# A change to a kernel

A Trainium2 kernel in raw Bass. Each change is traced through the code before it is run; then its result is given, and at the end why.

## The inputs

From the reference program:

~~~python
kernel_name = 'mk_decoder_postln_d1_seqx_r4_e786a2'
~~~

The reference program's inputs, by name, type and shape:

~~~text
x: float32 [16, 256, 256]
ctx_1024: float32 [16, 256, 256]
L0_attn_qkv_w: float32 [768, 256]
L0_attn_qkv_b: float32 [768]
L0_attn_proj_w: float32 [256, 256]
L0_attn_proj_b: float32 [256]
L0_xattn_Wq: float32 [256, 256]
L0_xattn_bq: float32 [256]
L0_xattn_Wk: float32 [256, 256]
L0_xattn_bk: float32 [256]
L0_xattn_Wv: float32 [256, 256]
L0_xattn_bv: float32 [256]
L0_ffn_gate_w: float32 [16, 256]
L0_ffn_w_gate_up: float32 [16, 256, 256]
L0_ffn_w_down: float32 [16, 128, 256]
L0_ffn_shared_w_gate: float32 [704, 256]
L0_ffn_shared_w_up: float32 [704, 256]
L0_ffn_shared_w_down: float32 [256, 704]
L0_ffn_shared_gate_w: float32 [1, 256]
~~~

## The kernel

This version passes the check below. Parts that the changes do not touch are left out, as marked.

~~~python
from contextlib import ExitStack
import numpy as np
import concourse.bass as bass
from concourse import mybir
P = 128
ALU = mybir.AluOpType
ACT = mybir.ActivationFunctionType
AX = mybir.AxisListType
F32 = mybir.dt.float32
F32R = mybir.dt.float32r
I32 = mybir.dt.int32
NB = 16
N = 256
# ... lines 14 to 18 left out
TILES = NB * TT
# ... lines 20 to 26 left out
E = 16
NR = E + 2
BLOCKS = 2 * NB * N // P + E - 1
# ... lines 30 to 33 left out
class Step:
    def __init__(self, turn, c, unroll=2):
        self.turn, self.c, self.unroll, self.static = turn, c, unroll, isinstance(turn, int)
        self.n = unroll * turn + c
        self.par = c % 2
    def __add__(self, k):
        return Step(self.turn, self.c + k, self.unroll)
    def __sub__(self, k):
        return Step(self.turn, self.c - k, self.unroll)
    def least(self, k):
        return not self.static or self.n >= k
    def inside(self):
        return not self.static or 0 <= self.n < NB
class Pipeline:
# ... lines 48 to 50 left out
    def use(self, step, name):
        mine = [u for u in self.users if u[1] == self.bank[name]]
        at = [u[0] for u in mine].index(name) + 1
        upto = step.n if step.static else self.loop0
        before = sum(0 <= i + u[2] < self.count for i in range(self.first, upto) for u in mine)
        if step.static:
            return before + sum(0 <= step.n + u[2] < self.count for u in mine[:at])
        return 2 * len(mine) * step.turn + (before + (step.c - self.loop0) * len(mine) + at)
    def steps(self, eng, body, shorter=0):
        loop1 = self.loop1 - shorter
        for i in range(self.first, self.loop0):
            body(Step(0, i))
        with eng.Fori(0, (loop1 - self.loop0) // 2) as j:
            body(Step(j, self.loop0))
            body(Step(j, self.loop0 + 1))
        for i in range(loop1, self.last + 1):
            body(Step(0, i))
# ... lines 68 to 72 left out
def apart(eng, met):
    eng.sem_inc(met, 1)
def self_attention(nc, a, heads_dram, stacks_dram, ident, expert_rows):
# ... lines 76 to 78 left out
    with ExitStack() as ctx:
# ... lines 80 to 150 left out
        def _(sp):
# ... lines 152 to 159 left out
            sp.dma_start(expert_rows.rearrange("(k p) d -> p k d", p=P),
                         no_rows[:].unsqueeze(1).broadcast_to([P, BLOCKS, D])).then_inc(rows_cleared, 16)
            def step(i):
                p, s, t, x = i + 1, i, i - 1, i - 2
                if (p + 1).inside():
                    if p.least(1):
                        sp.wait_ge(x_lo, p.n)
                    sp.dma_start(xT[(p + 1).par][:], xT_dram[:, :, bass.ds((p + 1).n * N, N)]).then_inc(xT_in[(p + 1).par], 16)
# ... lines 168 to 171 left out
                if x.inside():
                    sp.wait_ge(o_read, GROUPS * x.n + GROUPS)
                    sp.dma_start(heads_out[:, :, bass.ds(x.n * N, N)], o_sb[x.par][:]).then_inc(o_out[x.par], 16)
                if p.inside():
# ... lines 176 to 183 left out
                    if p.static and p.n < 2:
# ... lines 185 to 357 left out
        def _(dve):
# ... lines 359 to 369 left out
            dve.tensor_tensor(w_qkv[:, 1], w_raw[:], w_qkv[:, 0].bitcast(F32), ALU.subtract).then_inc(weights_lo, 1)
            def rotate(out, src, tile):
# ... lines 372 to 374 left out
                dve.tensor_tensor(o[:, :, :, 0:HD // 2], s[:, :, :, HD // 2:HD], w[:, :, :, 0:HD // 2], ALU.mult)
                return dve.tensor_tensor(o[:, :, :, HD // 2:HD], s[:, :, :, 0:HD // 2], w[:, :, :, HD // 2:HD], ALU.mult)
            def times_cos(out, src, tile):
                return dve.tensor_tensor(out.rearrange("p (q h d) -> p q h d", q=2, d=HD),
                                         src.rearrange("p (q h d) -> p q h d", q=2, d=HD),
                                         cos_t[:, tile].unsqueeze(2).broadcast_to([P, 2, H, HD]), ALU.mult)
# ... lines 381 to 383 left out
            for tile in range(TT):
# ... lines 385 to 387 left out
                dve.tensor_tensor(roped_b[:, tile], roped_b[:, tile], t2[:, 0], ALU.add).then_inc(bias_step, 1)
# ... lines 389 to 392 left out
            def lo_of(i, name, hl, hi_done, b):
                dve.wait_ge(hi_done, b.n + 1)
                bank = fetch(i, name)
                dve.tensor_tensor(hl[:, 1], bank.rearrange("p (c t) -> p c t", c=KC), hl[:, 0].bitcast(F32),
                                  ALU.subtract).then_inc(read[BANK[name]], 1)
# ... lines 398 to 403 left out
            def step(i):
                p, s, t, x = i + 1, i, i - 1, i - 2
                for n in range(H):
# ... lines 407 to 420 left out
                    if n == 3 and p.inside():
# ... lines 422 to 424 left out
                        dve.tensor_tensor(v_st[:], bank.rearrange("p (t d) -> p t d", t=TT),
                                          v_b[:].unsqueeze(1).broadcast_to([P, TT, D]), ALU.add).then_inc(read[BANK["V"]], 1)
# ... lines 427 to 432 left out
        def _(pool):
# ... lines 434 to 440 left out
            def step(i):
                p, s, t, x = i + 1, i, i - 1, i - 2
                if p.inside():
                    pool.wait_ge(x_hi, p.n + 1)
                    pool.tensor_tensor(x_hl[:, 1], xT[p.par][:], x_hl[:, 0].bitcast(F32), ALU.subtract).then_inc(x_lo, 1)
                if s.inside():
# ... lines 447 to 449 left out
                    if s.static and s.n < 2:
                        pool.wait_ge(zeroed, 2)
                    apart(pool, met_pool)
                    pool.tensor_copy(v_aug[s.par][:, :, :, 0:HD],
                                     v_st.rearrange("p t (h d) -> p t h d", d=HD)).then_inc(v_aug_done, 1)
                if p.inside():
                    for tile in range(TT):
                        pool.wait_ge(read[BANK[f"QK{tile}"]], use(i, f"QK{tile}"))
                        pool.tensor_tensor(t1[:, tile], t1[:, tile], t2[:, tile], ALU.add).then_inc(rope_b, 1)
                        pool.wait_ge(rope_b, TT * p.n + tile + 1)
                        if p.static and p.n == 0:
                            pool.wait_ge(bias_step, 2 * tile + 2)
                        pool.tensor_tensor(t1[:, tile], t1[:, tile], roped_b[:, tile], ALU.add).then_inc(roped, 1)
            pipe.steps(pool, step)
def cross_attention(nc, a, heads_dram, x2_all, x2T_hl, logits, ident):
# ... lines 465 to 468 left out
    with ExitStack() as ctx:
# ... lines 470 to 494 left out
        stats = sb("stats", [2, TT, 6])
        mv = sb("mv", [2, TT, 2])
        var_e = sb("var_e", [2, TT])
        rstd = sb("rstd", [2, TT])
# ... lines 499 to 516 left out
        met_dve = sem("c_met_dve")
# ... lines 518 to 529 left out
        stats_done = [sem(f"stats_done{w}") for w in range(2)]
        mv_done = [sem(f"mv_done{w}") for w in range(2)]
        var_done = [sem(f"var_done{w}") for w in range(2)]
        rstd_done = [sem(f"rstd_done{w}") for w in range(2)]
# ... lines 534 to 555 left out
        def one(ap, b, how):
            return ap[bass.ds(b.n, 1)].rearrange(how)
        block = ctx.enter_context(nc.Block())
        @block.sync
        def _(sp):
# ... lines 561 to 564 left out
            def load(b):
# ... lines 566 to 572 left out
                sp.dma_start(cT[b.par][:], cT_dram[:, :, bass.ds(b.n * N, N)]).then_inc(cT_in[b.par], 16)
                sp.dma_start(xr[b.par][:], one(x_dram, b, "o p t d -> p (o t) d")).then_inc(xr_in[b.par], 16)
            def step(i):
                b = i - 1
                if i.static and i.n == 0:
# ... lines 578 to 580 left out
                if b.inside():
                    sp.wait_ge(x2_done, TT * b.n + TT)
                    sp.dma_start(x2_all[:, bass.ds(b.n * TT, TT), :], x2[:]).then_inc(x2_out, 16)
                    sp.wait_ge(read[bank["X2T"]], use(i, "X2T"))
                    for part in range(2):
                        sp.dma_start(x2T_hl[part].rearrange("(c p) t -> p c t", p=P)[:, :, bass.ds(b.n * N, N)],
# ... lines 587 to 721 left out
        def _(dve):
            dve.memset(minus_half[:], -0.5).then_inc(consts, 1)
            dve.wait_ge(tables_in, 4 * 16)
            dve.tensor_scalar(xq_b[:], xq_b[:], float(D) ** -0.5, None, ALU.mult).then_inc(consts, 1)
            for n, (_, dst, raw) in enumerate(staged):
                dve.wait_ge(weights_hi, n + 1)
                dve.tensor_tensor(dst[:, 1], raw, dst[:, 0].bitcast(F32), ALU.subtract).then_inc(weights_lo, 1)
# ... lines 729 to 731 left out
            def lo_of(i, name, hl, hi_done, b):
                dve.wait_ge(hi_done, b.n + 1)
                out = fetch(i, name)
                dve.tensor_tensor(hl[:, 1], out.rearrange("p (c t) -> p c t", c=KC), hl[:, 0].bitcast(F32),
                                  ALU.subtract).then_inc(read[bank[name]], 1)
            def norm_stats(which, v, b):
                for q in range(TT):
                    last = dve.bn_stats(stats[:, which, q, :], v[:, q, :])
                last.then_inc(stats_done[which], 1)
                dve.wait_ge(stats_done[which], b.n + 1)
                apart(dve, met_dve)
                for q in range(TT):
                    last = dve.bn_aggr(mv[:, which, q, :], stats[:, which, q, :])
                last.then_inc(mv_done[which], 1)
            def norm_apply(which, v, b, done):
                dve.wait_ge(rstd_done[which], b.n + 1)
                dve.wait_ge(mv_done[which], b.n + 1)
                for q in range(TT):
                    dve.tensor_scalar(v[:, q, :], v[:, q, :], mv[:, which, q, 0:1], rstd[:, which, q:q + 1],
                                      ALU.subtract, ALU.mult).then_inc(done, 1)
            def heads_normed(b):
# ... lines 753 to 757 left out
                for t in range(TT):
                    last = dve.tensor_tensor(att[:, t].rearrange("p (d w) -> p d w", w=HD), heads[b.par][:, t, 0:HD, :],
                                             rec[:, t].unsqueeze(1).broadcast_to([P, HD, HD]), ALU.mult)
                last.then_inc(att_done, 1)
            def step(i):
                s, b, r = i, i - 1, i - 2
                if i.static and i.n == 0:
# ... lines 765 to 767 left out
                if r.inside():
                    dve.tensor_copy(logits[:, bass.ds(r.n * TT, TT), :],
# ... lines 770 to 775 left out
                if s.inside():
                    dve.wait_ge(xb_done, s.n + 1)
                    dve.tensor_tensor(x1[s.par][:], fetch(i, "PJ").rearrange("p (t d) -> p t d", t=TT), xb[:],
                                      ALU.add).then_inc(read[bank["PJ"]], 1)
# ... lines 780 to 788 left out
                if b.inside():
# ... lines 790 to 793 left out
                    for q in range(TT):
                        last = dve.scalar_tensor_tensor(out=x2[:, q, :], in0=out[:, q * D:(q + 1) * D],
                                                        scalar=rec2[:, q:q + 1], in1=x1[b.par][:, q, :],
                                                        op0=ALU.mult, op1=ALU.add)
# ... lines 798 to 800 left out
                if s.inside():
                    lo_of(i, "X1T", x1_hl, x1_hi, s)
                    dve.tensor_tensor(xv[:], fetch(i, "XV").rearrange("p (t d) -> p t d", t=TT),
                                      xv_b[:].unsqueeze(1).broadcast_to([P, TT, D]), ALU.add).then_inc(read[bank["XV"]], 1)
# ... lines 805 to 808 left out
                if s.inside():
# ... lines 810 to 812 left out
                    dve.tensor_tensor(xq_hl[:, 1], xq_f[:], xq_hl[:, 0].bitcast(F32), ALU.subtract).then_inc(xq_lo, 1)
# ... lines 814 to 817 left out
        def _(pool):
            def norm_root(which, b):
                pool.wait_ge(mv_done[which], b.n + 1)
                if b.least(1):
                    pool.wait_ge(x2_done if which else x1_done, TT * b.n)
                apart(pool, met_pool)
                pool.tensor_scalar(var_e[:, which], mv[:, which, :, 1], EPS, None, ALU.add).then_inc(var_done[which], 1)
                pool.wait_ge(var_done[which], b.n + 1)
                pool.tensor_tensor(rstd[:, which], var_e[:, which], minus_half[:], ALU.pow).then_inc(rstd_done[which], 1)
            def step(i):
                s, b = i, i - 1
                if s.inside():
                    pool.wait_ge(c_hi, s.n + 1)
                    pool.tensor_tensor(c_hl[:, 1], cT[s.par][:], c_hl[:, 0].bitcast(F32), ALU.subtract).then_inc(c_lo, 1)
# ... lines 832 to 834 left out
                    pool.tensor_tensor(xb[:], xr[s.par][:], pj_b[:].unsqueeze(1).broadcast_to([P, TT, D]), ALU.add).then_inc(xb_done, 1)
# ... lines 836 to 838 left out
                if s.inside():
                    pool.wait_ge(xk_hi, s.n + 1)
                    pool.tensor_tensor(xk_hl[:, 1], xk_f[:], xk_hl[:, 0].bitcast(F32), ALU.subtract).then_inc(xk_lo, 1)
# ... lines 842 to 844 left out
def routing(nc, a, logits, w_gu, w_dn, w_sgu, w_sdn, pos, block_expert, w_top, w_shared):
    RAWS = 2
    with ExitStack() as ctx:
# ... lines 848 to 854 left out
        blocks = sb("blocks", [BLOCKS])
        top1 = sb("top1", [TILES])
        top2 = sb("top2", [TILES])
        first = sb("first", [TILES])
        hit = sb("hit", [TILES, E])
        rest = sb("rest", [TILES, E])
        one1 = sb("one1", [TILES, E])
        one2 = sb("one2", [TILES, E])
        both = sb("both", [TILES, E])
        upto = [sb(f"upto{p}", [TILES, E]) for p in range(2)]
        rows = sb("rows", [TILES, E])
# ... lines 866 to 868 left out
        before = sb("before", [BLOCKS, E])
        ended = sb("ended", [BLOCKS])
        gap = sb("gap", [TILES])
        gap_exp = sb("gap_exp", [TILES])
        gate_exp = sb("gate_exp", [TILES])
        raw = [sb(f"raw{p}", [FC * D]) for p in range(RAWS)]
        ps_before = ctx.enter_context(nc.psum_tensor("ps_before", [P, TILES, E], F32))
        ps_total = ctx.enter_context(nc.psum_tensor("ps_total", [P, TILES, E], F32))
# ... lines 877 to 921 left out
        def _(pool):
            pool.memset(ones[:], 1.0).then_inc(ones_set, 1)
            for n in range(len(pieces)):
                pool.wait_ge(raw_hi, n + 1)
                pool.tensor_tensor(pieces[n][1](1), view(n), pieces[n][1](0).bitcast(F32), ALU.subtract).then_inc(raw_lo, 1)
# ... lines 927 to 934 left out
        def _(dve):
            def each(v):
                return v[:].unsqueeze(2).broadcast_to([P, TILES, E])
            expert_logits = logits[:, :, 0:E]
            fall = falling[:].unsqueeze(1).broadcast_to([P, TILES, E])
            dve.wait_ge(consts_in, 3 * 16)
            dve.tensor_reduce(top1[:], expert_logits, AX.X, ALU.max).then_inc(routed, 1)
            dve.wait_ge(routed, 1)
            dve.tensor_tensor(hit[:], expert_logits, each(top1), ALU.is_equal).then_inc(routed, 1)
            dve.wait_ge(routed, 2)
            dve.tensor_tensor(hit[:], hit[:], fall, ALU.mult).then_inc(routed, 1)
            dve.wait_ge(routed, 3)
            dve.tensor_reduce(first[:], hit[:], AX.X, ALU.max).then_inc(routed, 1)
            dve.wait_ge(routed, 4)
            dve.tensor_tensor(one1[:], fall, each(first), ALU.is_equal).then_inc(routed, 1)
            dve.wait_ge(routed, 5)
            dve.scalar_tensor_tensor(out=rest[:], in0=one1[:], scalar=-3.0e38, in1=expert_logits, op0=ALU.mult,
                                     op1=ALU.add).then_inc(routed, 1)
            dve.wait_ge(routed, 6)
            dve.tensor_reduce(top2[:], rest[:], AX.X, ALU.max).then_inc(routed, 1)
            dve.wait_ge(routed, 7)
            dve.tensor_tensor(gap[:], top2[:], top1[:], ALU.subtract).then_inc(gap_ready, 1)
            dve.tensor_tensor(hit[:], rest[:], each(top2), ALU.is_equal).then_inc(routed, 1)
            dve.wait_ge(routed, 8)
            dve.tensor_tensor(hit[:], hit[:], fall, ALU.mult).then_inc(routed, 1)
            dve.wait_ge(routed, 9)
            dve.tensor_reduce(first[:], hit[:], AX.X, ALU.max).then_inc(routed, 1)
            dve.wait_ge(routed, 10)
            dve.tensor_tensor(one2[:], fall, each(first), ALU.is_equal).then_inc(routed, 1)
            dve.wait_ge(routed, 11)
            dve.tensor_tensor(both[:], one1[:], one2[:], ALU.add).then_inc(both_ready, 1)
            dve.wait_ge(exps_done, 2)
            dve.tensor_scalar(top1[:], gap_exp[:], 1.0, None, ALU.add).then_inc(routed, 1)
            dve.tensor_scalar(top2[:], gate_exp[:], 1.0, None, ALU.add).then_inc(routed, 1)
            dve.wait_ge(routed, 13)
            dve.reciprocal(w_top[:, 0], top1[:]).then_inc(routed, 1)
            dve.reciprocal(w_shared[:], top2[:]).then_inc(routed, 1)
            dve.wait_ge(routed, 15)
            dve.tensor_tensor(w_top[:, 1], w_top[:, 0], gap_exp[:], ALU.mult).then_inc(routed, 1)
            dve.wait_ge(counted, 2)
            dve.tensor_copy(upto[0][:], ps_total[:, :, :]).then_inc(routed, 1)
            dve.wait_ge(routed, 17)
            dve.tensor_tensor(rows[:], ps_before[:, :, :], upto[0][:], ALU.subtract).then_inc(routed, 1)
            at, n, step = 0, 18, 1
            while step < TILES:
                dve.tensor_copy(upto[1 - at][:, 0:step], upto[at][:, 0:step])
                dve.tensor_tensor(upto[1 - at][:, step:], upto[at][:, step:], upto[at][:, 0:TILES - step],
                                  ALU.add).then_inc(routed, 1)
                at, n, step = 1 - at, n + 1, 2 * step
                dve.wait_ge(routed, n)
            dve.tensor_tensor(rows[:], rows[:], upto[at][:], ALU.add).then_inc(routed, 1)
            dve.tensor_copy(count_i[:], upto[at][:, TILES - 1]).then_inc(routed, 1)
            n += 2
            dve.wait_ge(routed, n)
            dve.tensor_scalar(count_i[:], count_i[:], P - 1, None, ALU.add).then_inc(routed, 1)
            dve.wait_ge(routed, n + 1)
            dve.tensor_scalar(count_i[:], count_i[:], LOG_P, None, ALU.logical_shift_right).then_inc(routed, 1)
            dve.wait_ge(routed, n + 2)
            dve.tensor_copy(room[:], count_i[:]).then_inc(routed, 1)
            dve.wait_ge(routed, n + 3)
            dve.tensor_copy(end[0][:], room[:]).then_inc(routed, 1)
            n += 4
            dve.wait_ge(routed, n)
            at, step = 0, 1
            while step < E:
                dve.tensor_copy(end[1 - at][:, 0:step], end[at][:, 0:step])
                dve.tensor_tensor(end[1 - at][:, step:], end[at][:, step:], end[at][:, 0:E - step], ALU.add).then_inc(routed, 1)
                at, n, step = 1 - at, n + 1, 2 * step
                dve.wait_ge(routed, n)
            dve.tensor_tensor(before[:], end[at][:].unsqueeze(1).broadcast_to([P, BLOCKS, E]),
                              blocks[:].unsqueeze(2).broadcast_to([P, BLOCKS, E]), ALU.is_le).then_inc(routed, 1)
            dve.tensor_tensor(room[:], end[at][:], room[:], ALU.subtract).then_inc(routed, 1)
            dve.wait_ge(routed, n + 2)
            dve.tensor_reduce(ended[:], before[:], AX.X, ALU.add).then_inc(routed, 1)
            dve.tensor_scalar(room[:], room[:], float(P), None, ALU.mult).then_inc(routed, 1)
            dve.wait_ge(routed, n + 4)
            dve.tensor_scalar(block_expert[:], ended[:], float(E - 1), None, ALU.min).then_inc(routed, 1)
            dve.tensor_tensor(rows[:], rows[:], room[:].unsqueeze(1).broadcast_to([P, TILES, E]), ALU.add).then_inc(routed, 1)
            dve.wait_ge(routed, n + 6)
            for k, one in enumerate((one1, one2)):
                dve.tensor_tensor(one[:], one[:], rows[:], ALU.mult).then_inc(routed, 1)
                dve.wait_ge(routed, n + 7 + 2 * k)
                dve.tensor_reduce((top1, top2)[k][:], one[:], AX.X, ALU.add).then_inc(routed, 1)
                dve.wait_ge(routed, n + 8 + 2 * k)
                dve.tensor_copy(pos[:, k], (top1, top2)[k][:])
def feed_forward(nc, a, x2_all, x2T_hl, w_gu, w_dn, w_sgu, w_sdn, pos, block_expert, w_top, w_shared, xs, ys, out, ident):
    GROUP = 512
# ... lines 1022 to 1027 stand in the diff
            return ctx.enter_context(nc.sbuf_tensor(name, [P] + shape, dt))
        def sem(name):
            return ctx.enter_context(nc.semaphore(name))
        xg = [sb(f"xg{p}", [2, KC, GROUP], F32R) for p in range(2)]
        hid = [sb(f"hid{p}", [GROUP]) for p in range(2)]
        hid_hl = [sb(f"hid_hl{p}", [2, GROUP], F32R) for p in range(2)]
        rows = [sb(f"rows{p}", [2, D]) for p in range(RING4)]
        where = [sb(f"where{p}", [2], I32) for p in range(RING4)]
        stats = [sb(f"f_stats{p}", [6]) for p in range(2)]
        mv = [sb(f"f_mv{p}", [2]) for p in range(2)]
        var_e = [sb(f"f_var_e{p}", [1]) for p in range(2)]
        rstd = [sb(f"f_rstd{p}", [1]) for p in range(2)]
        minus_half = sb("f_minus_half", [1])
        moved = [row[:, :, :] for row in rows]
        xe = [row[:, 0, :] for row in rows]
        ye = [row[:, 1, :] for row in rows]
        xeT_hl = [parts[:, :, 0:D].rearrange("p q (c t) -> p q c t", c=KC) for parts in hid_hl]
        heT_hl = [parts[:, :, D:D + P] for parts in hid_hl]
        he = [h[:, 0:P] for h in hid]
        ps = [ctx.enter_context(nc.psum_tensor(f"ps_f{g}", [P, 512], F32)) for g in range(8)]
        ps_gate, ps_up, ps_y = ps[0:2], ps[2:4], ps[4:8]
        ps_xeT, ps_gu, ps_heT, ps_ye = ps[0:2], ps[2:4], ps[4:6], ps[6:8]
        xg_in = [sem(f"xg_in{p}") for p in range(2)]
        gate_full = sem("gate_full")
        up_full = sem("up_full")
        silu_done = sem("silu_done")
        hid_done = sem("hid_done")
        hid_hi = sem("hid_hi")
        hid_lo = sem("hid_lo")
        y_full = sem("y_full")
        y_read = sem("y_read")
        row_copied = sem("row_copied")
        where_set = sem("where_set")
        scattered = [sem(f"scattered{p}") for p in range(RING4)]
        gathered = [sem(f"gathered{p}") for p in range(RING4)]
        xe_in = [sem(f"xe_in{p}") for p in range(RING4)]
        ye_out = [sem(f"ye_out{p}") for p in range(RING4)]
        xeT_full = sem("xeT_full")
        xeT_hi = sem("xeT_hi")
        xeT_lo = sem("xeT_lo")
        gu_full = sem("gu_full")
        he_silu = sem("he_silu")
        he_done = sem("he_done")
        heT_full = sem("heT_full")
        heT_hi = sem("heT_hi")
        heT_lo = sem("heT_lo")
        ye_full = sem("ye_full")
        ye_done = sem("ye_done")
        added = sem("added")
        summed = sem("summed")
        stats_done = sem("f_stats_done")
        mv_done = sem("f_mv_done")
        var_done = sem("f_var_done")
        rstd_done = sem("f_rstd_done")
        normed = sem("normed")
        out_done = sem("out_done")
        half_set = sem("half_set")
        met_dve = sem("h_met_dve")
        met_pool = sem("h_met_pool")
        xT_dram = x2T_hl.rearrange("q (c p) t -> p q c t", p=P)
        out_dram = out.rearrange("(t p) d -> p t d", p=P)
        xs_dram = xs.rearrange("(k p) d -> k p d", p=P)
# ... lines 1090 to 1104 stand in the diff
        def uses(k):
            return k.turn + k.c // RING4 + 1
        block = ctx.enter_context(nc.Block())
        @block.sync
        def _(sp):
            def load_group(g, parity):
                for part in range(2):
                    sp.dma_start(xg[parity][:, part].bitcast(F32), xT_dram[:, part, :, bass.ds(g * GROUP, GROUP)]
                                 ).then_inc(xg_in[parity], 16)
            def load_pair(j):
                for parity in range(2):
                    sp.wait_ge(up_full, CHUNKS * j + FC * (parity + 1))
                    load_group(2 * j + 2 + parity, parity)
            for g in range(2):
                load_group(g, g)
            with sp.Fori(0, 2) as j:
# ... lines 1121 to 1138 stand in the diff
            load_pair(2)
            with sp.Fori(0, TILES) as t:
                store(t)
            sp.wait_ge(out_done, 16 * TILES)
        @block.tensor
        def _(pe):
            def hidden(j, c):
                g, f = c // FC, c % FC
                n = CHUNKS * j + c
                if f == 0:
                    pe.wait_ge(xg_in[g], 32 * j + 32)
                if c >= 2 or not isinstance(j, int):
                    pe.wait_ge(silu_done, n - 1)
                product(pe, ps_gate[c % 2][:, :], lambda l, k: w_sgu[:, l, k, f * P:(f + 1) * P],
                        lambda r, k: xg[g][:, r, k, :]).then_inc(gate_full, 1)
                if c >= 2 or not isinstance(j, int):
                    pe.wait_ge(hid_done, n - 1)
                product(pe, ps_up[c % 2][:, :], lambda l, k: w_sgu[:, l, k, FF_PAD + f * P:FF_PAD + (f + 1) * P],
                        lambda r, k: xg[g][:, r, k, :]).then_inc(up_full, 1)
            def down(j, c):
                g, f = c // FC, c % FC
                if f == 0 and (g > 0 or not isinstance(j, int)):
                    pe.wait_ge(y_read, GT * (2 * j + g))
                pe.wait_ge(hid_lo, CHUNKS * j + c + 1)
                for q in range(GT):
                    for n, (l, r) in enumerate(((0, 0), (1, 0), (0, 1))):
                        last = pe.matmul(ps_y[q][:, 0:D], hid_hl[c % 2][:, l, q * P:(q + 1) * P],
                                         w_sdn[:, r, f, :], start=(f == 0 and n == 0), stop=(f == FC - 1 and n == 2))
                if f == FC - 1:
                    last.then_inc(y_full, 1)
            def pair(j):
                for c in range(CHUNKS):
                    hidden(j, c)
                    if c > 0:
                        down(j, c - 1)
                down(j, CHUNKS - 1)
            pair(0)
            with pe.Fori(0, 1) as j:
                pair(j + 1)
            pe.wait_ge(hid_done, 2 * CHUNKS)
            pe.wait_ge(y_read, 2 * 2 * GT)
            def step(k):
                b = k - 1
                if there(k):
                    pe.wait_ge(xe_in[k.c % RING4], 16 * uses(k))
                    if k.least(2):
                        pe.wait_ge(xeT_lo, k.n - 1)
                    for c in range(KC):
                        last = pe.transpose(ps_xeT[k.c % 2][:, c * P:(c + 1) * P], xe[k.c % RING4][:, c * P:(c + 1) * P], ident[:, :])
                    last.then_inc(xeT_full, 1)
                if b.least(0) and there(b):
                    e = pe.value_load(block_expert[0:1, bass.ds(b.n, 1)], min_val=0, max_val=E - 1)
                    pe.wait_ge(xeT_lo, b.n + 1)
                    if b.least(2):
                        pe.wait_ge(he_done, b.n - 1)
                    product(pe, ps_gu[b.c % 2][:, 0:D], lambda l, c: xeT_hl[b.c % 2][:, l, c, :],
                            lambda r, c: w_gu[:, bass.ds(e, 1), r, c, :].rearrange("p o n -> p (o n)")).then_inc(gu_full, 1)
                b = k - 2
                if b.least(0) and there(b):
                    pe.wait_ge(he_done, b.n + 1)
                    if b.least(2):
                        pe.wait_ge(heT_lo, b.n - 1)
                    pe.transpose(ps_heT[b.c % 2][:, 0:P], he[b.c % 2][:, :], ident[:, :]).then_inc(heT_full, 1)
                b = k - 3
                if b.least(0) and there(b):
                    e = pe.value_load(block_expert[0:1, bass.ds(b.n, 1)], min_val=0, max_val=E - 1)
                    pe.wait_ge(heT_lo, b.n + 1)
                    if b.least(2):
                        pe.wait_ge(ye_done, b.n - 1)
                    product(pe, ps_ye[b.c % 2][:, 0:D], lambda l, c: heT_hl[b.c % 2][:, l, :],
                            lambda r, c: w_dn[:, bass.ds(e, 1), r, :].rearrange("p o n -> p (o n)"), 1).then_inc(ye_full, 1)
            expert_steps(pe, step)
            pe.wait_ge(heT_lo, BLOCKS)
            pe.wait_ge(ye_done, BLOCKS)
            with pe.Fori(0, 2) as j:
                pair(j + 2)
        @block.scalar
        def _(act):
            def chunk(j, c):
                n = CHUNKS * j + c
                act.wait_ge(gate_full, n + 1)
                if c >= 2 or not isinstance(j, int):
                    act.wait_ge(hid_lo, n - 1)
                act.activation(hid[c % 2][:], ps_gate[c % 2][:, :], ACT.Silu).then_inc(silu_done, 1)
                act.wait_ge(hid_done, n + 1)
                if c >= 2 or not isinstance(j, int):
                    act.wait_ge(up_full, n)
                act.copy(hid_hl[c % 2][:, 0], hid[c % 2][:]).then_inc(hid_hi, 1)
            def pair(j):
                for c in range(CHUNKS):
                    chunk(j, c)
            pair(0)
            with act.Fori(0, 1) as j:
                pair(j + 1)
            def step(k):
                if there(k):
                    act.wait_ge(xeT_full, k.n + 1)
                    if k.least(2):
                        act.wait_ge(gu_full, k.n - 1)
                    act.copy(xeT_hl[k.c % 2][:, 0], ps_xeT[k.c % 2][:, 0:D].rearrange("p (c t) -> p c t", c=KC)).then_inc(xeT_hi, 1)
                b = k - 1
                if b.least(0) and there(b):
                    act.wait_ge(gu_full, b.n + 1)
                    if b.least(2):
                        act.wait_ge(heT_full, b.n - 1)
                    act.activation(he[b.c % 2][:], ps_gu[b.c % 2][:, 0:P], ACT.Silu).then_inc(he_silu, 1)
                b = k - 2
                if b.least(0) and there(b):
                    act.wait_ge(heT_full, b.n + 1)
                    if b.least(2):
                        act.wait_ge(ye_full, b.n - 1)
                    act.copy(heT_hl[b.c % 2][:, 0], ps_heT[b.c % 2][:, 0:P]).then_inc(heT_hi, 1)
            expert_steps(act, step)
            with act.Fori(0, 2) as j:
                pair(j + 2)
        @block.vector
        def _(dve):
            def chunk(j, c):
                n = CHUNKS * j + c
                dve.wait_ge(silu_done, n + 1)
                dve.wait_ge(up_full, n + 1)
                dve.tensor_tensor(hid[c % 2][:], hid[c % 2][:], ps_up[c % 2][:, :], ALU.mult).then_inc(hid_done, 1)
                dve.wait_ge(hid_hi, n + 1)
                dve.tensor_tensor(hid_hl[c % 2][:, 1], hid[c % 2][:], hid_hl[c % 2][:, 0].bitcast(F32), ALU.subtract).then_inc(hid_lo, 1)
            def outputs(j, g):
                dve.wait_ge(y_full, 2 * j + g + 1)
                dve.wait_ge(row_copied, GT * (2 * j + g + 1))
                for q in range(GT):
                    t = GT * (2 * j + g) + q
# ... lines 1268 to 1279 stand in the diff
            def step(k):
                if there(k):
                    dve.wait_ge(xeT_hi, k.n + 1)
                    dve.tensor_tensor(xeT_hl[k.c % 2][:, 1], ps_xeT[k.c % 2][:, 0:D].rearrange("p (c t) -> p c t", c=KC),
                                      xeT_hl[k.c % 2][:, 0].bitcast(F32), ALU.subtract).then_inc(xeT_lo, 1)
                b = k - 1
                if b.least(0) and there(b):
                    dve.wait_ge(he_silu, b.n + 1)
                    dve.tensor_tensor(he[b.c % 2][:], he[b.c % 2][:], ps_gu[b.c % 2][:, P:2 * P], ALU.mult).then_inc(he_done, 1)
                b = k - 2
                if b.least(0) and there(b):
                    dve.wait_ge(heT_hi, b.n + 1)
                    dve.tensor_tensor(heT_hl[b.c % 2][:, 1], ps_heT[b.c % 2][:, 0:P], heT_hl[b.c % 2][:, 0].bitcast(F32),
                                      ALU.subtract).then_inc(heT_lo, 1)
                b = k - 3
                if b.least(0) and there(b):
                    dve.wait_ge(ye_full, b.n + 1)
                    if b.least(RING4):
                        dve.wait_ge(ye_out[b.c % RING4], 16 * uses(b) - 16)
# ... lines 1299 to 1325 stand in the diff
            pool.wait_ge(half_set, 1)
            def scatter(j, c):
                t = RING4 * j + c
                if not isinstance(j, int):
                    pool.wait_ge(scattered[c], 32 * j)
                apart(pool, met_pool)
                pool.tensor_copy(where[c][:], pos[:, :, bass.ds(t, 1)].rearrange("p k o -> p (k o)")).then_inc(where_set, 1)
                pool.tensor_copy(moved[c][:, 0], tile(t)).then_inc(row_copied, 1)
                pool.wait_ge(where_set, t + 1)
                pool.wait_ge(row_copied, t + 1)
                apart(pool, met_pool)
                for k in range(2):
                    pool.indirect_dma_start(out=xs, out_offset=bass.IndirectOffsetOnAxis(ap=where[c][:, k:k + 1], axis=0),
                                            in_=moved[c][:, 0], in_offset=None).then_inc(scattered[c], 16)
            for c in range(RING4):
                scatter(0, c)
            with pool.Fori(0, TILES // RING4 - 1) as j:
                for c in range(RING4):
                    scatter(j + 1, c)
            for p in range(RING4):
                pool.wait_ge(ye_out[p], 16 * ((BLOCKS - p + RING4 - 1) // RING4))
            def gather(j, c):
                t = RING4 * j + c
                if not isinstance(j, int):
                    pool.wait_ge(summed, t - RING4 + 1)
                apart(pool, met_pool)
                pool.tensor_copy(where[c][:], pos[:, :, bass.ds(t, 1)].rearrange("p k o -> p (k o)")).then_inc(where_set, 1)
                pool.wait_ge(where_set, TILES + t + 1)
                apart(pool, met_pool)
                for k in range(2):
                    pool.indirect_dma_start(out=moved[c][:, k], out_offset=None, in_=ys,
                                            in_offset=bass.IndirectOffsetOnAxis(ap=where[c][:, k:k + 1], axis=0)
                                            ).then_inc(gathered[c], 16)
            def root(j, c):
                t = RING4 * j + c
                pool.wait_ge(mv_done, t + 1)
                apart(pool, met_pool)
                pool.tensor_scalar(var_e[c % 2][:], mv[c % 2][:, 1:2], EPS, None, ALU.add).then_inc(var_done, 1)
                pool.wait_ge(var_done, t + 1)
                pool.tensor_tensor(rstd[c % 2][:], var_e[c % 2][:], minus_half[:], ALU.pow).then_inc(rstd_done, 1)
            for c in range(RING4):
                gather(0, c)
            with pool.Fori(0, TILES // RING4 - 1) as j:
                for c in range(RING4):
                    root(j, c)
                    gather(j + 1, c)
            for c in range(RING4):
                root(TILES // RING4 - 1, c)
def layer(nc, a, out):
    def dram(name, shape):
        return nc.dram_tensor(name, shape, F32, kind="Internal").ap()
    stacks = dram("stacks", (2, 2, 2, D, N))
    heads = dram("heads_out", (H * 2 * HD, NB * N))
    x2T_hl = dram("x2T_parts", (2, D, NB * N))
    xs = dram("expert_rows", (BLOCKS * P, D))
    ys = dram("expert_outputs", (BLOCKS * P, D))
    with ExitStack() as ctx:
        def sb(name, shape, dt=F32):
            return ctx.enter_context(nc.sbuf_tensor(name, [P] + shape, dt))
        ident = sb("ident", [P])
        self_attention(nc, a, heads, stacks, ident, xs)
        logits = sb("logits", [TILES, NR])
        x2_all = sb("x2_all", [TILES, D])
        cross_attention(nc, a, heads, x2_all, x2T_hl, logits, ident)
        w_gu = sb("w_gu", [E, 2, KC, 2 * P], F32R)
        w_dn = sb("w_dn", [E, 2, D], F32R)
        w_sgu = sb("w_sgu", [2, KC, 2 * FF_PAD], F32R)
        w_sdn = sb("w_sdn", [2, FC, D], F32R)
        pos = sb("pos", [2, TILES], I32)
        block_expert = sb("block_expert", [BLOCKS], I32)
        w_top = sb("w_top", [2, TILES])
        w_shared = sb("w_shared", [TILES])
        routing(nc, a, logits, w_gu, w_dn, w_sgu, w_sdn, pos, block_expert, w_top, w_shared)
        feed_forward(nc, a, x2_all, x2T_hl, w_gu, w_dn, w_sgu, w_sdn, pos, block_expert, w_top, w_shared, xs, ys, out, ident)
def host_arrays(v):
    f = {k: np.ascontiguousarray(x) for k, x in v.items()}
    out = {
        "x": f["x"],
        "xT": np.ascontiguousarray(f["x"].reshape(NB * N, D).T),
        "ctxT": np.ascontiguousarray(f["ctx_1024"].reshape(NB * N, D).T),
# ... lines 1406 to 1435 left out
    out["blocks"] = np.tile(np.arange(BLOCKS, dtype=np.float32), (P, 1))
# ... lines 1437 to 1447 left out
~~~

## The check

Each version is built for the chip and then run in the instruction-level simulator with its race detector on. The run must end, and the outputs must be finite and agree with the reference within bounds. A version can fail by a data race, a semaphore race, a deadlock, NaN or inf, wrong values, a read of memory that it has not written, or a refusal by the build. The simulator fills memory that was never written with NaN and refuses most reads of bytes that still belong to an earlier tile.

## Change 1, to the kernel above

~~~diff
--- before.py
+++ after.py
@@ -1022,6 +1022,7 @@
     GT = GROUP // P
     GROUPS_ALL = TILES // GT
     CHUNKS = 2 * FC
+    PAIR_TILES = TILES // 2
     RING4 = 4
     with ExitStack() as ctx:
         def sb(name, shape, dt=F32):
@@ -1090,15 +1091,15 @@
         ys_dram = ys.rearrange("(k p) d -> k p d", p=P)
         def tile(t):
             return x2_all[:, bass.ds(t, 1), :].rearrange("p o d -> p (o d)")
-        def expert_steps(eng, body):
+        def expert_steps(eng, body, ahead=0):
             start = 3 + RING4
-            turns = (BLOCKS - start) // RING4
+            turns = (BLOCKS - start) // RING4 - ahead
             for k in range(start):
                 body(Step(0, k, RING4))
             with eng.Fori(0, turns) as j:
                 for c in range(start, start + RING4):
                     body(Step(j, c, RING4))
-            for k in range(start + RING4 * turns, BLOCKS + 3):
+            for k in range(start + RING4 * turns, BLOCKS + 3 + ahead):
                 body(Step(0, k, RING4))
         def there(k):
             return not k.static or 0 <= k.n < BLOCKS
@@ -1121,18 +1122,23 @@
                 load_pair(j)
             for p in range(RING4):
                 sp.wait_ge(scattered[p], 32 * TILES // RING4)
+            def load_block(k):
+                if k.least(RING4):
+                    sp.wait_ge(xeT_full, k.n - RING4 + 1)
+                sp.dma_start(xe[k.c % RING4][:], xs_dram[bass.ds(k.n, 1)].rearrange("o p d -> p (o d)")
+                             ).then_inc(xe_in[k.c % RING4], 16)
             def step(k):
-                if there(k):
-                    if k.least(RING4):
-                        sp.wait_ge(xeT_full, k.n - RING4 + 1)
-                    sp.dma_start(xe[k.c % RING4][:], xs_dram[bass.ds(k.n, 1)].rearrange("o p d -> p (o d)")
-                                 ).then_inc(xe_in[k.c % RING4], 16)
-                y = k - 3
+                if k.static and k.n == 0:
+                    for b in range(RING4 - 1):
+                        load_block(Step(0, b, RING4))
+                if there(k + 3):
+                    load_block(k + 3)
+                y = k - 4
                 if there(y) and y.least(0):
                     sp.wait_ge(ye_done, y.n + 1)
                     sp.dma_start(ys_dram[bass.ds(y.n, 1)].rearrange("o p d -> p (o d)"), ye[y.c % RING4][:]
                                  ).then_inc(ye_out[y.c % RING4], 16)
-            expert_steps(sp, step)
+            expert_steps(sp, step, 1)
             def store(t):
                 sp.wait_ge(normed, t + 1)
                 sp.dma_start(out_dram[:, bass.ds(t, 1), :].rearrange("p o d -> p (o d)"), tile(t)).then_inc(out_done, 16)
@@ -1268,12 +1274,44 @@
                     dve.scalar_tensor_tensor(out=tile(t), in0=ps_y[q][:, 0:D],
                                              scalar=w_shared[:, bass.ds(t, 1)], in1=tile(t), op0=ALU.mult,
                                              op1=ALU.add).then_inc(y_read, 1)
-            def pair(j):
+            def combine(j, c):
+                t = PAIR_TILES * j + c
+                v = tile(t)
+                dve.wait_ge(gathered[c % RING4], 32 * (PAIR_TILES // RING4 * j + c // RING4) + 32)
+                dve.scalar_tensor_tensor(out=v, in0=moved[c % RING4][:, 0], scalar=w_top[:, 0, bass.ds(t, 1)], in1=v, op0=ALU.mult,
+                                         op1=ALU.add).then_inc(added, 1)
+                dve.wait_ge(added, t + 1)
+                dve.scalar_tensor_tensor(out=v, in0=moved[c % RING4][:, 1], scalar=w_top[:, 1, bass.ds(t, 1)], in1=v, op0=ALU.mult,
+                                         op1=ALU.add).then_inc(summed, 1)
+                dve.wait_ge(summed, t + 1)
+                apart(dve, met_dve)
+                dve.bn_stats(stats[c % 2][:], v).then_inc(stats_done, 1)
+                dve.wait_ge(stats_done, t + 1)
+                apart(dve, met_dve)
+                dve.bn_aggr(mv[c % 2][:], stats[c % 2][:]).then_inc(mv_done, 1)
+            def norm(j, c):
+                t = PAIR_TILES * j + c
+                dve.wait_ge(mv_done, t + 1)
+                dve.wait_ge(rstd_done, t + 1)
+                dve.tensor_scalar(tile(t), tile(t), mv[c % 2][:, 0:1], rstd[c % 2][:], ALU.subtract, ALU.mult).then_inc(normed, 1)
+            def pair(j, finish=None):
                 for c in range(CHUNKS):
                     chunk(j, c)
                     if c == FC:
                         outputs(j, 0)
+                        if finish is not None:
+                            dve.wait_ge(y_read, GT * (2 * j + 1))
+                    if finish is not None:
+                        combine(finish, c)
+                        if c > 0:
+                            norm(finish, c - 1)
                 outputs(j, 1)
+                if finish is not None:
+                    dve.wait_ge(y_read, GT * (2 * j + 2))
+                    for c in range(CHUNKS, PAIR_TILES):
+                        combine(finish, c)
+                        norm(finish, c - 1)
+                    norm(finish, PAIR_TILES - 1)
             pair(0)
             with dve.Fori(0, 1) as j:
                 pair(j + 1)
@@ -1299,27 +1337,7 @@
                     dve.tensor_copy(ye[b.c % RING4][:], ps_ye[b.c % 2][:, 0:D]).then_inc(ye_done, 1)
             expert_steps(dve, step)
             with dve.Fori(0, 2) as j:
-                pair(j + 2)
-            dve.wait_ge(y_read, TILES)
-            with dve.Fori(0, TILES // RING4) as j:
-                for c in range(RING4):
-                    t = RING4 * j + c
-                    v = tile(t)
-                    dve.wait_ge(gathered[c], 32 * j + 32)
-                    dve.scalar_tensor_tensor(out=v, in0=moved[c][:, 0], scalar=w_top[:, 0, bass.ds(t, 1)], in1=v, op0=ALU.mult,
-                                             op1=ALU.add).then_inc(added, 1)
-                    dve.wait_ge(added, t + 1)
-                    dve.scalar_tensor_tensor(out=v, in0=moved[c][:, 1], scalar=w_top[:, 1, bass.ds(t, 1)], in1=v, op0=ALU.mult,
-                                             op1=ALU.add).then_inc(summed, 1)
-                    dve.wait_ge(summed, t + 1)
-                    apart(dve, met_dve)
-                    dve.bn_stats(stats[c % 2][:], v).then_inc(stats_done, 1)
-                    dve.wait_ge(stats_done, t + 1)
-                    apart(dve, met_dve)
-                    dve.bn_aggr(mv[c % 2][:], stats[c % 2][:]).then_inc(mv_done, 1)
-                    dve.wait_ge(mv_done, t + 1)
-                    dve.wait_ge(rstd_done, t + 1)
-                    dve.tensor_scalar(v, v, mv[c % 2][:, 0:1], rstd[c % 2][:], ALU.subtract, ALU.mult).then_inc(normed, 1)
+                pair(j + 2, j)
         @block.gpsimd
         def _(pool):
             pool.memset(minus_half[:], -0.5).then_inc(half_set, 1)
~~~

### Trace

1. Hunks, in order.
 - A new constant `PAIR_TILES = TILES // 2`.
 - `expert_steps` gains `ahead`, shifting loop trips and the tail.
 - SP: `load_block` is split out and runs three blocks early; the store moves from k-3 to k-4. It touches `rows` slots, `xe_in`, `xeT_full`, `ye_done`, `ye_out`.
 - DVE: `combine` and `norm` are interleaved into `pair(j, finish)`. They touch `x2_all`, `moved`, `stats`, `mv`, `rstd`, `gathered`, `added`, `summed`, `normed`, `y_read`.
 - DVE: the final combine loop goes, with its `dve.wait_ge(y_read, TILES)`.

2. Sizes. N=256, NB=16 and P=128, so BLOCKS = 64+15 = 79. `hid_hl` of 512 columns holds `0:D` and `D:D+P`, and TT tiles of 128 make N, so TT=2 and TILES=32. D=256 fits the indices. GT=4, PAIR_TILES=16. FC is in omitted lines; step 7 bounds it.

3. SP trip counts. start=7; the other engines take (79-7)//4 = 18 turns. SP takes 17, so its loop covers k=7..74 and its tail `range(75, 83)`.
 - Loads: k=0 issues blocks 0,1,2, then 3. The loop's last k=74 loads 77. k=75 loads 78. k=76 gives `there(79)` false. A dynamic index reaches at most 77, so no read passes the end of `xs`.
 - Stores: k=4 stores 0; the last k=82 stores 78. For k<4, y is negative and static, so `there(y)` is false. Each of the 79 blocks is loaded once and stored once.
 - Slots: `Step(j, c+3)` keeps n = 4j+c+3 and slot (c+3)%4, equal to n%4. Pool's final `ye_out` counts are 20,20,20,19 blocks, which the stores meet.

4. Can an early load overwrite a slot still being read? Block 7 waits for `xeT_full >= 4`, so block 3, the previous tenant of slot 3, has been transposed. At step k, block k+3 waits for `xeT_full >= k`, meaning block k-1, the same slot. PE waited on that slot's `xe_in` before transposing, so two loads on one `xe_in` are never in flight together. Blocks 0..3 need no such wait, since SP first waits for `scattered[p]` at 256 on all four. The scatters have then read `moved` and written `xs`.

5. Can the later store close a cycle? DVE copies block b into its `ye` slot after `ye_out` for b-4.
 - SP issues store b-4 at step b, after the load of b+3, which waits for the transpose of b-1.
 - PE transposes b-1 at its step b-1, whose waits reach `xeT_lo` of b-3; the preceding PE step needs DVE work of steps b-3 and earlier.
 - DVE blocks only at its step b+3, with step b+2 behind it. ACT likewise runs ahead of that point.
 - With b=4: store 0 needs load 7, which needs transpose of 3; that needs block 3 loaded at SP step 0. The chain ends.
 In the tail, loads stop and stores need only `ye_done`. No cycle arises.

6. Removed wait: do `combine(0, c)` reads of tiles 0..15 follow the `outputs` writes of pairs 0 and 1? DVE has no direct wait on `y_read` 16 there, and the Trainium skill says back-to-back Vector instructions are not a safe read-after-write without a semaphore. PE, however, executes `pe.wait_ge(y_read, 2*2*GT)` = 16 before its first expert transpose. DVE's first expert work waits on `xeT_hi`, which follows `xeT_full`. That path orders all sixteen writes before DVE's expert steps, hence before the combine. The later `y_read` waits cover the rest.

7. Second finishing trip: pair 3, finish 1, tiles 16..31. Tiles 16..19 had a wait for 4*5=20 in pair 2, and 20..23 for 24. Tiles 24..27 are written by `outputs(3,0)` at c==FC, followed by wait 28; combine of 24 comes at c=8. Tiles 28..31 are written after the loop, followed by wait 32; their combines must not begin earlier, so CHUNKS<=12, that is FC<=6, is required. Does FC exceed 6?
 - Bytes per partition live in `feed_forward`: x2_all 32768, w_gu 65536, w_dn 32768, xg 16384, hid 4096, hid_hl 8192, rows 8192, logits 2304, ident 512, pos 256, block_expert 316, w_top 256, w_shared 128, about 171.7 thousand before small tiles.
 - w_sgu takes 4096*FC and w_sdn 2048*FC. The Trainium skill's SBUF page gives about 208 KiB, 212,992 bytes, as usable. The remaining 41 thousand over 6144 gives FC at most 6.
 Since the earlier version fits, FC<=6. With FC=6 the loop takes tiles 16..27 and the tail 28..31; a smaller FC lengthens the tail.

8. Tile coverage. For FC=6, c=0..11 combines 0..11 and norms 0..10; the tail combines 12..15 and norms 11..14, then 15. Each tile is normed once, in ascending order, so `normed >= t+1` in `store` still names tile t. `gathered` waits: tile 0 at 32, tile 4 at 64, tile 16 at 32*4+32=160, tile 31 at 32*7+32=256. Slot c%4 gives 32 per tile (two DMAs), and the full count is awaited.

9. Does norm one tile late break the two-slot buffers? Order is combine(c+1), norm(c), combine(c+2). combine(c+1) writes parity (c+1)%2, so `mv[c%2]` survives until norm(c) has read it. Pool's root(c) read of `mv` ends before `rstd_done` c+1, which norm(c) awaits. Pool rewrites `rstd[c%2]` in root(c+2) only after `mv_done` c+3, signalled by bn_aggr in combine(c+2), behind norm(c) on the strict-FIFO Vector queue with intervening semaphore waits. At the pair boundary, norm(15) precedes combine of 16 and parity stays even.

10. Pool against DVE. Pool does root(t), then gather(t+4), which needs `summed` t+1. combine(4) needs gather(4), behind root(0), which needs `mv_done` 1 from combine(0). norm(3) follows combine(4) and needs root(3), behind gather(6), which needs `summed` 3. All already happened. `moved` is refilled only after `summed`, so neither row is overwritten early.

11. Other engines under the interleave. DVE's first combine in pair 2 waits for a gather, which waits for all `ye_out`. SP has issued those stores before `load_pair(2)`, so PE's pair 2 is not in that chain. `load_pair(2)` then needs `up_full` of pair 2, which depends on DVE chunks that proceed after each combine. Output stores wait behind it, but nothing waits on them except SP's end.

12. Within `combine`, the second add waits on `added`, bn_stats on `summed`, bn_aggr on `stats_done`, norm on `mv_done` and `rstd_done`. Operands are the former SBUF ones and all names are defined in scope.

13. Weighing. No fault was reached. The riskiest new access is the combine of tiles 24..31, closed by the `y_read` waits given FC<=6 from the space bound. The missing direct wait for tiles 0..15 is closed by PE's `y_read` wait at 16. The forecast is a pass.

Verdict before the run: it passes the check (chance of passing: 88 in 100).

### Result

The version passed the check.

## Why change 1 passed

A near version failed with a data race:

~~~text
RaceCondition: Single-core race (core 0)
READ(x2_all) without proper synchronization with prior op WRITE(x2_all) which is DVE instruction #1508, but this READ is only synchronized with DVE instructions through #1505.
[cut]
~~~

From that version to this one:

~~~diff
--- before.py
+++ after.py
@@ -1300,4 +1300,6 @@
                     if c == FC:
                         outputs(j, 0)
+                        if finish is not None:
+                            dve.wait_ge(y_read, GT * (2 * j + 1))
                     if finish is not None:
                         combine(finish, c)
@@ -1306,4 +1308,5 @@
                 outputs(j, 1)
                 if finish is not None:
+                    dve.wait_ge(y_read, GT * (2 * j + 2))
                     for c in range(CHUNKS, PAIR_TILES):
                         combine(finish, c)
~~~

The weakest place is tiles that `outputs` and `combine` share within one pair. The old tail read them only after `dve.wait_ge(y_read, TILES)`; the change removes that wait and starts `combine(finish, c)` inside the pair.

In pair 3, `outputs(3, 0)` writes tiles 24..27 and `outputs(3, 1)` writes 28..31, while `combine(1, c)` reads tile 16 + c. The waits `GT * (2 * j + 1)` = 28 and `GT * (2 * j + 2)` = 32 stand between. Tiles 16..23 have the same waits at 20 and 24 in pair 2. Tiles 0..15 have PE's `pe.wait_ge(y_read, 2 * 2 * GT)` = 16, carried to DVE by `xeT_full` and `xeT_hi`.

The near version differs only by lacking the two `y_read` waits. Its run reports an `x2_all` read synchronized with DVE only through #1505, while #1508 wrote it: likely a `combine` read of `v` after the writes of `outputs`. The printed part of the message names neither the reading instruction nor which of the two waits it missed, and adding one alone is not run.

The deciding rule comes from the message and from the Trainium skill's VectorE page, which agree: order on the Vector queue does not by itself make a read after a write safe. The check wants a semaphore between the two, which that page lists among the remedies.

On a chip. No chip run of this version is shown, and a pass in the simulator leaves that open.

The trace in hindsight. Step 7 decided it, with step 6 for the first sixteen tiles. The recount agrees: waits of 20, 24, 28 and 32, SP loop k=7..74 with tail to 82, and `ye_out` of 20, 20, 20, 19 blocks.

Step 7 rests on a left-out `FC`, bounded by space: 171,708 bytes of named buffers leave about 41,100, and 6144 per unit of `FC` gives at most 6, assuming `FF_PAD` is `FC * P`. The pass is consistent with that bound. In the simulator it also settles the doubts over the shifted SP stores in step 5, and over the two-slot `mv` and `rstd` buffers in step 9.

To carry over. When a trailing loop on the Vector engine is moved in among the instructions that write its inputs, find for each tile the semaphore wait that replaces the removed one, counted against that tile's own writer.
